# A change to a kernel

A Trainium2 kernel in raw Bass. Each change is traced through the code before it is run; then its result is given, and at the end why.

## The inputs

From the reference program:

~~~python
kernel_name = 'mk_decoder_postln_d1_seqx_r4_4f0264'
~~~

The reference program's inputs, by name, type and shape:

~~~text
x: float32 [1, 2048, 256]
ctx_1024: float32 [1, 1601, 256]
L0_attn_rotation_params: float32 [16, 16]
L0_attn_entangle_params: float32 [16, 16]
L0_xattn_Wq: float32 [256, 256]
L0_xattn_bq: float32 [256]
L0_xattn_Wk: float32 [256, 256]
L0_xattn_bk: float32 [256]
L0_xattn_Wv: float32 [256, 256]
L0_xattn_bv: float32 [256]
L0_xattn_Wo: float32 [256, 256]
L0_xattn_bo: float32 [256]
L0_ffn_weight_q: int8 [256, 256]
L0_ffn_weight_scale: float32 [256]
L0_ffn_bias: float32 [256]
~~~

## The kernel

This version passes the check below. Parts that the changes do not touch are left out, as marked.

~~~python
from contextlib import ExitStack
import math
import numpy as np
import concourse.bass as bass
from concourse import mybir
P = 128
F32 = mybir.dt.float32
F32R = mybir.dt.float32r
BF16 = mybir.dt.bfloat16
I8 = mybir.dt.int8
ALU = mybir.AluOpType
ACT = mybir.ActivationFunctionType
AX = mybir.AxisListType
L, D, H, DH = 2048, 256, 16, 16
NT = L // P
LC = 1601
NCT = (LC + P - 1) // P
CT = D // P
ROWS = 3 * DH
KROWS = ROWS + 2
GROUP = 64
RING = 3
UNITS = 16
AHEAD = 21
EX_RING = 3
FILL_USES = 2 * AHEAD + 1
CHUNK = 512
NF = 9
EPS = 1e-5
TOPK = int(2 * math.log(L))
NEG = -3.0e38
ROUND = 1.5 * 2.0 ** 23
C1, S1, R2 = math.cos(math.pi / 8), math.sin(math.pi / 8), math.sqrt(0.5)
K_PARTS = [(0, 0), (16, 1), (32, 0)]
Q_PARTS = [(0, 0), (16, 0), (32, 1)]
LOADS = 2 * (len(K_PARTS) + len(Q_PARTS))
LATE_LOADS = 8
RAW_HEADS = 2
RAW_ROWS = GROUP + KROWS
def tables():
    f1 = np.arange(NF)
    a, b = np.arange(P), np.arange(P)
    ang = 2 * np.pi * ((a[:, None, None] * (f1[None, :, None] + 16 * b[None, None, :])) % L) / L
    c, s = np.cos(ang), np.sin(ang)
    t1 = np.stack([c, s, -s], axis=2)
    t2 = np.stack([c.transpose(2, 1, 0), s.transpose(2, 1, 0)], axis=2)
    wt = np.where((f1 == 0) | (f1 == 8), 1.0, 2.0)
    ang16 = 2 * np.pi * ((f1[:, None] * np.arange(16)[None, :]) % 16) / 16
    w16 = np.stack([np.cos(ang16), -np.sin(ang16)], 1) * wt[:, None, None] / (L * D)
    e16 = np.stack([np.cos(ang16), np.sin(ang16)], 1) * wt[:, None, None] / L
    sgn = np.where(a < 64, 1.0, -1.0)
    f = np.float32
    part, row = np.arange(P) % GROUP // DH, np.zeros((P, 8))
    k_low, q_low = (np.isin(part, [o // DH for o, m in parts if m]) for parts in (K_PARTS, Q_PARTS))
    used = part < 3
    for n, (low, by) in enumerate(((q_low, DH ** -0.5), (k_low, 1.0))):
        row[:, 2 * n] = np.where(low, by, -by) * used
        row[:, 2 * n + 1] = by * low
    row[:, 6] = np.where(used, 0.0, -1.0)
    return {
        "tab_rows": row.astype(f), "tab_ones": np.ones((1, L), f),
        "tab_fwd": t1.astype(f), "tab_inv": t2.astype(f),
        "tab_w16": np.ascontiguousarray(w16.reshape(18, 16)).astype(f),
        "tab_e16": np.ascontiguousarray(e16.transpose(2, 0, 1).reshape(16, 18)).astype(f),
        "tab_sign": np.stack([sgn, -sgn], 1).astype(f),
        "tab_block": np.concatenate([np.kron(np.eye(16), np.ones((1, 16))), np.ones((16, P))], 1).astype(f),
        "tab_ident": np.eye(P).astype(f),
    }
def decoder_layer(nc, A, out):
    ctx = ExitStack()
    base = (nc.sbuf_base + 31) // 32 * 32
    KB = 1024
    names = [0]
    def sb(off, shape, dt=F32):
        names[0] += 1
        return nc.alloc_sbuf_tensor_at(f"t{names[0]}", shape, dt, offset=base + off)
    O_X, O_Y, O_KV, O_KQ = 0, 16 * KB, 32 * KB, 64 * KB
    O_SP, O_P, O_OSB, O_V = 88 * KB, 120 * KB, 136 * KB, 140 * KB
    O_T1, O_T2, O_FR, O_S, O_RING = 146 * KB, 160 * KB, 170 * KB, 186 * KB, 191 * KB + 768
    class Region:
        def __init__(self, at, end):
            self.at, self.end = at, end
        def __call__(self, shape, dt=F32):
            size = int(np.prod(shape[1:])) * {F32: 4, F32R: 4, BF16: 2, I8: 1}[dt]
            t = sb(self.at, shape, dt)
            self.at += (size + 31) // 32 * 32
            assert self.at <= self.end, (self.at, self.end)
            return t
    xT = sb(O_FR, [P, CT, L])
    high_r = [[sb(at + 8 * KB * n, [P, L], F32R) for n in range(2)] for at in (O_SP, O_T1)]
    high = [[t[:, :].bitcast(F32) for t in ts] for ts in high_r]
    low = [sb(O_SP + 16 * KB + 8 * KB * n, [P, L]) for n in range(2)]
    raws = sb(O_P, [P, RAW_HEADS, L])
    raw = [raws[0:RAW_ROWS, h, :] for h in range(RAW_HEADS)]
    ctxT = sb(O_T1, [P, CT, LC])
    weights = sb(O_T2, [P, 4 * CT, D])
    wkT, wqT, wvT, wo = (weights[:, CT * n:CT * n + CT, :] for n in range(4))
    sum_junk = sb(O_V + 2 * KB, [P, LC], BF16)
    bias_b = sb(O_V, [P, 2 * D])
    bias_row = sb(O_T2 + 8 * KB, [1, 2 * D])
    ab = sb(O_OSB, [P, CT, 2 * D])
    x_sb = sb(O_X, [P, NT, D])
    y_sb = x_sb
    k_ring = [sb(o, [P, L], F32R) for o in (O_KQ, O_KQ + 16 * KB, O_RING)]
    q_ring = [sb(o, [P, L], F32R) for o in (O_KQ + 8 * KB, O_Y, O_RING + 8 * KB)]
    probs = [sb(O_P + 2 * KB * n, [P, CHUNK]) for n in range(8)]
    o_sb = [sb(O_OSB + 2 * KB * n, [P, CHUNK]) for n in range(2)]
    v_ring = [sb(O_Y + 8 * KB + 2 * KB * b, [P, NT, 32]) for b in range(RING)]
    kv = sb(O_KV, [P, NT, 2 * D])
# ... lines 110 to 112 left out
    mid = Region(O_FR, O_FR + 16 * KB)
    attn = [sb(O_V + KB * b, [P, NT, DH]) for b in range(RING)]
    bo_b, ws_b, fb_b = mid([P, D]), mid([P, D]), mid([P, D])
    wffn_int8, wffn = mid([P, CT, D], I8), mid([P, CT, D], BF16)
# ... lines 117 to 123 left out
    stats = mid([P, NT, 2, 6])
    amax, xscale, xinv = mid([P, NT]), mid([P, NT]), mid([P, NT])
    top, wsum, nmax = mid([16, 16]), mid([16, 1]), mid([16, 1])
    wrec_b = mid([P, 1])
    small = Region(O_S, O_RING)
    ident, identb = small([P, P]), small([P, P], BF16)
    cols = small([P, 5 * CT])
    rotc, entc, bqc, bkc, bvc = (cols[:, CT * n:CT * n + CT] for n in range(5))
    ones_row = small([1, P])
    head_cols, row_cols, coef = small([P, RAW_HEADS, 5 * CT]), small([P, 8]), small([P, 4, RAW_HEADS])
    rotq = small([P, CT])
    mx, negm = small([P, 2, NT, 2]), small([P, NT])
    mT, recip = small([2 * NT, P]), small([P, 2, 4, 4])
    msplit = small([P, 8, NT])
    msplit_high = msplit[:, 0, :].bitcast(F32R)
    csum, gvec, bb, extra = small([P, CT]), small([P, CT]), small([1, 1]), small([1, 1])
    assert base + O_RING + 16 * KB <= 229344
    x1 = sb(O_X, [P, NT, D])
    spec = sb(O_KV, [P, NF, 5, D])
    gtab = sb(O_KV + 46 * KB, [P, NF, 2, P])
    y1 = sb(O_P, [P, 16, D])
    scr1 = sb(O_Y, [P, 16, D])
    junk = sb(O_OSB + 8 * KB, [P, 2, D])
    c_marked = [sb(O_X + 512 * n, [16, P]) for n in range(3)]
    cand, own, keep, bar, picked = (sb(O_X + 2 * KB + 64 * n, [16, 16]) for n in range(5))
    spread, all_marked, flags = (sb(O_X + (3 + n) * KB, [16, 16, 16]) for n in range(3))
    all_rest = sb(O_X + 6 * KB, [16, 16, 16])
    gtmp = sb(O_OSB, [P, 2, 2, P])
    c_big = sb(O_OSB, [P, 8, D])
    z = sb(O_SP, [P, NF, 2, D])
    zs_a, zs_b = sb(O_SP + 18 * KB, [P, 14, D]), sb(O_X, [P, 16, D])
    x2 = sb(O_Y, [P, NT, D])
    x2b = sb(O_KV, [P, NT, D])
    TILE_OF = [0, 8] + [t for n in range(1, 8) for t in (n, 16 - n)]
    GROUPS = 4
# ... lines 159 to 163 left out
    x3 = sb(O_X, [P, NT, D])
    ps = ctx.enter_context(nc.psum_tensor("ps", [P, 8, CHUNK], F32))
    mx_ps = [ps[:, 0:2, :], ps[:, 2:4, :]]
    LEFT = H * UNITS
    LAST_MAX = LEFT - AHEAD - 1
    WIDE_FROM = 4 * (LAST_MAX + 3)
    WIDE_RING = (1, 2, 3, 4, 5, 6)
    def ex_at(e):
        return WIDE_RING[(e - WIDE_FROM) % len(WIDE_RING)] if e >= WIDE_FROM else 4 + e % EX_RING
    def ex_bank(e):
        return ps[:, ex_at(e), :]
    def ex_before(e):
        for n in range(e - 1, max(e - 8, -1), -1):
            if ex_at(n) == ex_at(e):
                return n
        return None
# ... lines 180 to 182 left out
    ks = nc.dram_tensor("k_parts", [2, D, L], F32, kind="Internal").ap()
    qs = nc.dram_tensor("q_parts", [2, D, L], F32, kind="Internal").ap()
    sems = {}
    def S(name):
        if name not in sems:
            sems[name] = ctx.enter_context(nc.semaphore(name))
        return sems[name]
    HALF = L // 2
    LAST_USES = FILL_USES + 2 + 2 * LAST_MAX + (LAST_MAX + UNITS - 12) // UNITS + LAST_MAX // UNITS
    CTX_BANKS = (4, 5, 7)
    V_BANK = (1, 2, 3, 0, 1, 2, 5, 6, 3)
# ... lines 194 to 196 left out
    SLOT_R = {0: 0, 8: 1, 4: 2, 2: 4, 6: 5, 1: 8, 7: 9, 3: 10, 5: 11}
    SLOT_I = {4: 3, 2: 6, 6: 7, 1: 12, 7: 13, 3: 14, 5: 15}
    X_ORDER = [0, 8, 4, 1, 7, 3, 5, 2, 6]
    F_ORDER = [0, 8, 4, 2, 6, 1, 7, 3, 5]
    slot = [zs_a[:, n, :] for n in range(14)] + [zs_b[:, n, :] for n in range(16)]
    F1, F2, G1, G3, SA1, SA2, SB1, SB2 = slot[22:30]
    O = {4: c_big[:, 4, :], 1: y1[:, 4, :], 2: y1[:, 5, :], 3: y1[:, 6, :], 5: y1[:, 7, :], 6: y1[:, 8, :], 7: y1[:, 9, :]}
    SD = c_big[:, 5, :]
    block = ctx.enter_context(nc.Block())
    def load(sp, b, h):
        for r in (0, GROUP):
            for o, m in K_PARTS:
                sp.dma_start(k_ring[b][r + o:r + o + DH, :].bitcast(F32), ks[m, bass.ds(h * DH, DH), :])\
                  .then_inc(kq_loaded[b], 16)
            for o, m in Q_PARTS:
                sp.dma_start(q_ring[b][r + o:r + o + DH, :].bitcast(F32), qs[m, bass.ds(h * DH, DH), :])\
                  .then_inc(kq_loaded[b], 16)
    def mT_uses(h):
        before = min(h * UNITS + 11, LEFT - AHEAD - 1)
        return FILL_USES + 2 + 2 * before + 2 * h + 1
    def rows(sp, b, uses):
        sp.wait_ge(S("mx_free"), uses + 2)
        for r in (0, GROUP):
            sp.dma_start(q_ring[b][r + ROWS:r + KROWS, :].bitcast(F32).rearrange("p (t i) -> p t i", i=P), mT[:, :])\
              .then_inc(m_rows[b], 16)
    @block.sync
    def _(sp):
        def raw_rows(h, r, name):
            x3 = A["xT"][h * DH:(h + 1) * DH, r].unsqueeze(0).broadcast_to([3, DH, r.stop - r.start])
            for at in (0, GROUP):
                sp.dma_start(raws[at:at + ROWS, h, r], x3).then_inc(S(name), 16)
        raw_rows(0, slice(0, HALF), "raw0_in0")
        ones = A["tab_ones"].unsqueeze(1)
        sp.dma_start(raws[ROWS:GROUP, :, :], ones.broadcast_to([DH, RAW_HEADS, L])).then_inc(S("pads_in"), 16)
        sp.dma_start(raws[GROUP + ROWS:RAW_ROWS, :, :], ones.broadcast_to([KROWS - ROWS, RAW_HEADS, L]))\
          .then_inc(S("pads_in"), 16)
        raw_rows(0, slice(HALF, L), "raw0_in1")
        sp.dma_start(weights[:, :, :], A["weights"].rearrange("(g p) n -> p g n", p=P)).then_inc(S("weights_in"), 16)
        raw_rows(1, slice(0, L), "raw1_in")
        sp.dma_start(ctxT[:, :, :], A["ctxT"].rearrange("(c p) t -> p c t", p=P)).then_inc(S("ctx_in"), 16)
        for c in range(CT):
            sp.dma_start(xT[:, c, :], A["xT"][c * P:(c + 1) * P, :]).then_inc(S(f"xT_in{c}"), 16)
        x_v = A["x"].rearrange("(n p) c -> p n c", p=P)
        for i in range(4):
            sp.dma_start(x_sb[:, 4 * i:4 * i + 4, :], x_v[:, 4 * i:4 * i + 4, :]).then_inc(S("x_in"), 16)
        def send_parts(c):
            sp.wait_ge(S("high_ready"), 2 * c + 2)
            for m, tiles in enumerate((high[c], low)):
                if m:
                    sp.wait_ge(S("low_ready"), 2 * c + 2)
                sp.dma_start(qs[m, c * P:(c + 1) * P, :], tiles[0][:, :]).then_inc(parts_out[c], 16)
                sp.dma_start(ks[m, c * P:(c + 1) * P, :], tiles[1][:, :]).then_inc(parts_out[c], 16)
# ... lines 249 to 259 left out
        assert len(late) + 1 == LATE_LOADS
        sp.wait_ge(S("kv_ps"), NCT)
        sp.wait_ge(S("csum_ready"), CT)
        sp.wait_ge(parts_out[1], 64)
# ... lines 264 to 273 left out
        for k in range(GROUPS):
# ... lines 275 to 277 left out
            tiles = sorted(TILE_OF[4 * k:4 * k + 4])
            while tiles:
                n = 2 if len(tiles) > 1 and tiles[1] == tiles[0] + 1 else 1
                r = slice(tiles[0], tiles[0] + n)
                sp.dma_start(o_v[:, r, :], x3[:, r, :]).then_inc(S("stored"), 16)
                stores, tiles = stores + 1, tiles[n:]
        sp.wait_ge(S("stored"), 16 * stores)
    @block.tensor
    def _(pe):
        pe.sem_inc(S("quads_done"), 2)
        def fold(n):
            if n == 0:
                pe.wait_ge(S("weights_in"), 16)
                pe.wait_ge(S("cols_in"), 16)
            c = n % CT
            if n < 8:
                e, half = n // 4, n // 2 % 2
                wl, wr = ((wkT, wqT), (wvT, wo))[half]
                pe.matmul(ps[:, 4 + e, half * D:(half + 1) * D], wl[:, c, e * P:(e + 1) * P], wr[:, c, :],
                          start=(c == 0), stop=(c == CT - 1))
            elif n < 12:
                half = n // 2 % 2
                bl, wr = ((bkc, wqT), (bvc, wo))[half]
                pe.matmul(ps[0:1, 7, half * D:(half + 1) * D], bl[:, c:c + 1], wr[:, c, :],
                          start=(c == 0), stop=(c == CT - 1))
            elif n < 16:
                e = n // 2 % 2
                pe.matmul(ps[:, 6, e:e + 1], wkT[:, c, e * P:(e + 1) * P], bqc[:, c:c + 1],
                          start=(c == 0), stop=(c == CT - 1))
            else:
                last = pe.matmul(ps[0:1, 6, 4:5], bkc[:, c:c + 1], bqc[:, c:c + 1],
                                 start=(c == 0), stop=(c == CT - 1))
                if c == CT - 1:
                    last.then_inc(S("fold_ps"), 1)
        def context(n):
            t, half, c = n // 4, n // 2 % 2, n % 2
            if n == 0:
                pe.wait_ge(S("ctx_in"), 16)
                pe.wait_ge(S("ones_set"), 1)
                pe.wait_ge(S("fold_sb"), 5)
                pe.matmul(ps[:, 6, :], ones_row[0:1, :], bias_row[0:1, :], start=True, stop=True)\
                  .then_inc(S("fold_ps"), 1)
            if n % 4 == 0 and t >= 3:
                pe.wait_ge(S("kv_sb"), t - 2)
            m = min(P, LC - t * P)
            last = pe.matmul(ps[0:m, CTX_BANKS[t % 3], half * D:(half + 1) * D], ctxT[:, c, t * P:t * P + m],
                             ab[:, c, half * D:(half + 1) * D], start=(c == 0), stop=(c == CT - 1))
            if n % 4 == 3:
                last.then_inc(S("kv_ps"), 1)
        def maxima(b, half, tile, use, slot):
            pe.wait_ge(S("mx_free"), use + 1)
            for n in range(2):
                k0, r = half * 1024 + n * CHUNK, slice(n * GROUP, n * GROUP + ROWS)
                last = pe.matmul(mx_ps[slot][:, n, :], q_ring[b][r, tile * P:(tile + 1) * P],
                                 k_ring[b][r, k0:k0 + CHUNK], start=True, stop=True)
            last.then_inc(S("mx_ready"), 1)
        def turn_maxima(h, use, slot, late=False):
            pe.wait_ge(S("split_ready"), h + 1)
            pe.wait_ge(S("mx_free"), use + (2 if late else 1))
            pe.transpose(mt_ps[slot], msplit[:, :, :].rearrange("p m t -> p (m t)"), ident[:, :])\
              .then_inc(S("mx_ready"), 1)
        def scores(n, c):
            h, j, e = n // UNITS, n % UNITS, 4 * n + c
            b = h % RING
            if j == 0 and c == 0:
                pe.wait_ge(m_rows[b], h // RING * 32 + 32)
            if ex_before(e) is not None:
                pe.wait_ge(S("probs_ready"), ex_before(e) + EX_RING + 1)
            elif e >= WIDE_FROM:
                pe.wait_ge(S("mx_free"), LAST_USES + 2)
            r = slice(c % 2 * GROUP, c % 2 * GROUP + KROWS)
            pe.matmul(ex_bank(e), k_ring[b][r, j * P:(j + 1) * P],
                      q_ring[b][r, c * CHUNK:(c + 1) * CHUNK], start=True, stop=True).then_inc(S("scores_ready"), 1)
        def values(n):
            h, j = n // UNITS, n % UNITS
            if j == 0:
                pe.wait_ge(S("o_copied"), h + 1)
                pe.wait_ge(S("v_ready"), h + 1)
            pe.wait_ge(S("probs_ready"), 4 * n + 4 + EX_RING)
            for c in range(4):
                last = pe.matmul(o_ps[32 * c:32 * c + 32, :], v_ring[h % RING][:, j, :],
                                 probs[4 * (n % 2) + c][:, :], start=(j == 0), stop=(j == UNITS - 1))
            last.then_inc(S("quads_done"), 1)
        def turn_out(h, bank, use, slot, late=False):
            pe.wait_ge(S("o_copied"), h + 2)
            pe.wait_ge(S("mx_free"), use + (2 if late else 1))
            for s in range(4):
                last = pe.transpose(mx_ps[slot][:, 0, s * P:(s + 1) * P], o_sb[bank][:, s * P:(s + 1) * P], ident[:, :])
            last.then_inc(S("mx_ready"), 1)
        done, FIRST = 0, 12
        use = 0
        for step in range(2 * AHEAD):
            g, half = step // 2, step % 2
            if step == 0:
                pe.wait_ge(S("first_parts"), 2)
            elif step == 1:
                pe.wait_ge(S("first_parts"), 3)
            elif step == UNITS:
                pe.wait_ge(S("first_parts"), 4)
            if g == UNITS and half == 0:
                pe.wait_ge(S("second_parts"), 2)
            if g == UNITS + 1 and half == 0:
                pe.wait_ge(S("consts_in"), 32)
                turn_maxima(0, use, use % 2)
                use += 1
            maxima(g // UNITS, half, g % UNITS, use, use % 2)
            use += 1
            if 3 <= step < 9:
                for n in range(3 * (step - 3), 3 * (step - 3) + 3):
                    fold(n)
            while step >= FIRST and done < 4 * NCT and done * (2 * UNITS + 2 - FIRST) < (step + 1 - FIRST) * 4 * NCT:
                context(done)
                done += 1
            if step == 2 * AHEAD - 3:
                pe.wait_ge(S("fold_sb"), 6)
                pe.wait_ge(S("kv_sb"), NCT)
                for c in range(EX_RING):
                    scores(0, c)
            elif step == 2 * AHEAD - 2:
                scores(0, 3)
        pe.wait_ge(S("v_set"), RING)
# ... lines 399 to 402 left out
        for n in range(LEFT):
            h, j, g = n // UNITS, n % UNITS, n + AHEAD
            late = n > LAST_MAX
            mx_slot = lambda: 0 if late else use % 2
            mb = g // UNITS % RING
            values(n)
            if more(n + 1):
                scores(n + 1, 3)
            if j == 12 and more(n + UNITS):
                turn_maxima(h + 1, use, mx_slot(), late)
                use += 1
            if more(g):
                if g % UNITS == 0:
                    pe.wait_ge(kq_loaded[mb], (g // UNITS // RING + (1 if mb >= RAW_HEADS else 0)) * (16 * LOADS))
                maxima(mb, 0, g % UNITS, use, mx_slot())
                use += 1
# ... lines 419 to 431 left out
        all_uses = use + 1
        def forward(src, cols, f, re, im):
            yr = src[:, SLOT_R[f], cols]
            odd = f not in (0, 8)
            pe.matmul(re, tab_fwd[:, f, 0, :], yr, start=True, stop=not odd)
            if odd:
                pe.matmul(re, tab_fwd[:, f, 2, :], src[:, SLOT_I[f], cols], start=False, stop=True)
            last = pe.matmul(im, tab_fwd[:, f, 1, :], yr, start=True, stop=not odd)
            if odd:
                last = pe.matmul(im, tab_fwd[:, f, 0, :], src[:, SLOT_I[f], cols], start=False, stop=True)
            return last
# ... lines 443 to 455 left out
        def values_dft(n, bank):
            f = F_ORDER[n]
            forward(kvy, slice(D, 2 * D), f, ps[:, bank, 0:D], ps[:, bank, D:2 * D]).then_inc(S("vf_ps"), 1)
# ... lines 459 to 484 left out
        pe.matmul(o, tab_inv[:, 0, 0, :], rj[:, :, 0:2], start=True, stop=False)
        pe.matmul(o, tab_inv[:, 0, 1, :], rj[:, :, 2:4], start=False, stop=True).then_inc(S("u_ps"), 1)
        pe.wait_ge(S("u_sb"), 1)
        pe.transpose(ps[0:18, 1, 0:P], u_sb[:, :], ident[:, :]).then_inc(S("u_ps"), 1)
        pe.wait_ge(S("u_sb"), 2)
        pe.matmul(ps[0:16, 2, 0:P], w16[:, :], uT[:, :], start=True, stop=True).then_inc(S("corr_ps"), 1)
        values_dft(6, V_BANK[6])
        pe.wait_ge(S("cand_spread"), 1)
        pe.matmul(ps[0:16, 4, 0:2 * P], ones16[0:16, 0:16], spread[:, :, :].rearrange("p b j -> p (b j)"),
                  start=True, stop=True).then_inc(S("cand_all"), 1)
        values_dft(7, V_BANK[7])
        values_dft(8, V_BANK[8])
        pe.wait_ge(S("w_ready"), 1)
        pe.matmul(ps[:, 7, 0:1], ones16[0:16, :], wsum[0:16, :], start=True, stop=True).then_inc(S("wsum_ps"), 1)
        pe.matmul(ps[:, 0, 0:18], w_tiles[:, :], e16[:, :], start=True, stop=True).then_inc(S("h_ps"), 1)
        pe.wait_ge(S("h_sb"), 4)
        o = ps[:, 1, 0:18].rearrange("p (f m) -> p f m", m=2)
        pe.matmul(o, tab_fwd[:, 0, 0, :], hh[:, :, 0:2], start=True, stop=False)
        pe.matmul(o, tab_fwd[:, 0, 1, :], hh[:, :, 2:4], start=False, stop=True).then_inc(S("h_ps"), 1)
        pe.wait_ge(S("vf_sb"), 2 * NF)
        for n, f in enumerate(F_ORDER):
# ... lines 506 to 510 left out
            if f in (0, 8):
                pe.matmul(o, gtab[:, f, 0, :], spec[:, f, 2, :], start=True, stop=False)
                last = pe.matmul(o, gtab[:, f, 1, :], spec[:, f, 3, :], start=False, stop=True)
            else:
                pe.matmul(o, gtab[:, f, 0, :], spec[:, f, 2:4, :].rearrange("p a c -> p (a c)"), start=True, stop=False)
                last = pe.matmul(o, gtab[:, f, 1, :], spec[:, f, 3:5, :].rearrange("p a c -> p (a c)"),
                                 start=False, stop=True)
            last.then_inc(S("z_ps"), 1)
        pe.wait_ge(S("wffn_ready"), 1)
# ... lines 520 to 532 left out
                for c in range(CT):
                    last = pe.matmul(ps[:, 4 + 2 * (k % 2) + n // 2, n % 2 * D:(n % 2 + 1) * D],
                                     xqT[:, 4 * k + n, c * P:(c + 1) * P], wffn[:, c, :],
                                     start=(c == 0), stop=(c == CT - 1))
            last.then_inc(S("ffn_ps"), 1)
    @block.scalar
    def _(act):
        act.sem_inc(S("probs_ready"), EX_RING)
        act.sem_inc(S("o_copied"), 1)
        act.dma_start(row_cols[:, :], A["tab_rows"]).then_inc(S("head_cols_in"), 16)
        act.wait_ge(S("head_cols_set"), 1)
        for h in range(RAW_HEADS):
            for at in (0, GROUP):
                act.dma_start(head_cols[at:at + ROWS, h, :],
                              A["cols"][h * DH:(h + 1) * DH, :].unsqueeze(0).broadcast_to([3, DH, 5 * CT]))\
                   .then_inc(S("head_cols_in"), 16)
        act.dma_start(cols[:, :], A["cols"]).then_inc(S("cols_in"), 16)
        act.dma_start(ident[:, :], A["tab_ident"]).then_inc(S("consts_in"), 16)
        act.wait_ge(S("coef_ready"), 4)
        act.wait_ge(S("pads_in"), 32)
        for n in range(4):
            r = slice(n // 2 * HALF, n // 2 * HALF + HALF)
            act.wait_ge(S(f"raw0_in{n // 2}"), 32)
            ring, m = ((k_ring, 2), (q_ring, 0))[n % 2]
            act.activation(ring[0][0:RAW_ROWS, r], raw[0][:, r], ACT.Copy,
                           scale=coef[0:RAW_ROWS, m, 0:1]).then_inc(S("first_high"), 1)
        act.wait_ge(S("raw1_in"), 32)
        for ring, m in ((k_ring, 2), (q_ring, 0)):
            act.activation(ring[1][0:RAW_ROWS, :], raw[1], ACT.Copy,
                           scale=coef[0:RAW_ROWS, m, 1:2]).then_inc(S("second_high"), 1)
        def take_high(c):
            act.wait_ge(S(f"xT_in{c}"), 16)
            act.wait_ge(S("rotq_ready"), 1)
            for kq, by in enumerate((rotq, entc)):
                act.activation(high_r[c][kq][:, :], xT[:, c, :], ACT.Copy, scale=by[:, c:c + 1])\
                   .then_inc(S("high_ready"), 1)
        act.wait_ge(S("fold_ps"), 1)
        act.activation(bias_row[0:1, :], ps[0:1, 7, :], ACT.Copy).then_inc(S("fold_sb"), 1)
        for e in range(CT):
            act.activation(ab[:, e, :], ps[:, 4 + e, :], ACT.Copy).then_inc(S("fold_sb"), 1)
        act.activation(gvec[:, :], ps[:, 6, 0:2], ACT.Copy).then_inc(S("fold_sb"), 1)
        act.activation(bb[0:1, :], ps[0:1, 6, 4:5], ACT.Copy).then_inc(S("fold_sb"), 1)
        act.wait_ge(S("fold_ps"), 2)
        act.activation(bias_b[:, :], ps[:, 6, :], ACT.Copy).then_inc(S("fold_sb"), 1)
        act.wait_ge(S("consts_in"), 16)
        act.activation(identb[:, :], ident[:, :], ACT.Copy).then_inc(S("consts_in"), 16)
        for t in range(NCT):
            if t == 3:
                take_high(0)
            if t == 9:
                act.wait_ge(S("ctx_in"), 16)
                for c in range(CT):
                    if c:
                        act.wait_ge(S("csum_ready"), c)
                    act.activation(sum_junk[:, :], ctxT[:, c, :], ACT.Copy, accum_out=csum[:, c:c + 1])\
                       .then_inc(S("csum_ready"), 1)
            act.wait_ge(S("kv_ps"), t + 1)
            if t == NCT - 1:
                act.wait_ge(S("kv_zero"), 1)
            n = min(P, LC - t * P)
            act.activation(kv[0:n, t, :], ps[0:n, CTX_BANKS[t % 3], :], ACT.Copy).then_inc(S("kv_sb"), 1)
        take_high(1)
        act.wait_ge(S("second_parts"), 2)
        def exps(n, r):
            if r == 0:
                act.wait_ge(S("quads_done"), n + 1)
            act.wait_ge(S("scores_ready"), 4 * n + r + 1)
            act.activation(probs[4 * (n % 2) + r][:, :], ex_bank(4 * n + r), ACT.Exp).then_inc(S("probs_ready"), 1)
        def copy_out(h, bank):
            act.wait_ge(S("quads_done"), (h + 1) * UNITS + 2)
            act.activation(o_sb[bank][:, :], o_ps, ACT.Copy).then_inc(S("o_copied"), 1)
        for n in range(LEFT):
            h, j = n // UNITS, n % UNITS
            for r in range(3):
                exps(n, r)
            if j == 0 and n:
                copy_out(h - 1, (h + 1) % 2)
            exps(n, 3)
        copy_out(H - 1, (H - 1) % 2)
        act.wait_ge(S("fold_ps"), 3)
        act.activation(extra[0:1, :], ps[0:1, 3, 0:1], ACT.Copy).then_inc(S("fold_sb"), 1)
        for n, f in enumerate(X_ORDER):
            act.wait_ge(S("kf_ps"), n + 1)
            act.activation(spec[:, f, 0:2, :], ps[:, n % 4, :].rearrange("p (a c) -> p a c", a=2), ACT.Copy)\
               .then_inc(S("kf_sb"), 1)
            if 1 <= n <= 4:
                g = n - 1
                act.wait_ge(S("nbias_ready"), g + 1)
                for t in (8 + 2 * g, 9 + 2 * g):
                    act.activation(x1[:, t, :], y_sb[:, t, :], ACT.Identity, bias=nbias[:, t:t + 1],
                                   scale=rstd[:, t:t + 1]).then_inc(S("x1_act"), 1)
        def values_spec(n):
            f, b = F_ORDER[n], V_BANK[n]
            act.wait_ge(S("vf_ps"), n + 1)
            act.activation(spec[:, f, 2:4, :], ps[:, b, :].rearrange("p (a c) -> p a c", a=2), ACT.Copy)\
               .then_inc(S("vf_sb"), 1)
            act.activation(spec[:, f, 4, :], ps[:, b, 0:D], ACT.Copy, scale=-1.0).then_inc(S("vf_sb"), 1)
        for n in range(6):
            values_spec(n)
        act.wait_ge(S("u_ps"), 2)
        act.activation(uT[:, :], ps[0:18, 1, 0:P], ACT.Copy).then_inc(S("u_sb"), 1)
        values_spec(6)
        values_spec(7)
# ... lines 636 to 644 left out
        def norm2(k, first, last):
            act.wait_ge(S("nbias2_ready"), k + 1)
            for n in range(4 * k + first, 4 * k + last):
                act.activation(x2[:, n, :], x2[:, n, :], ACT.Identity, bias=nbias[:, n:n + 1],
                               scale=rstd[:, n:n + 1]).then_inc(S("x2_ready"), 1)
        norm2(0, 0, 4)
        for k in range(GROUPS):
            g = slice(4 * k, 4 * k + 4)
            act.wait_ge(S("xinv_ready"), k + 1)
            for n in range(4 * k, 4 * k + 4):
                act.activation(xq[:, n % 4, :], x2[:, n, :], ACT.Copy, bias=ROUND, scale=xinv[:, n:n + 1])\
                   .then_inc(S("xq_ready"), 1)
            if k + 1 < GROUPS:
                norm2(k + 1, 0, 2)
            act.wait_ge(S("xqc_ready"), k + 1)
            act.activation(xqb[:, g, :], xqc[:, :, :], ACT.Copy, bias=-ROUND).then_inc(S("xqb_ready"), 1)
            if k + 1 < GROUPS - 1:
                norm2(k + 1, 2, 4)
            act.wait_ge(S("xqT_ps"), k + 1)
            act.activation(xqT[:, g, :], ps[:, k % 2, :].bitcast(BF16).rearrange("p (n c) -> p n c", n=4),
                           ACT.Copy).then_inc(S("xqT_sb"), 1)
        for n in range(NT - 2):
            if n % 4 == 0:
                act.wait_ge(S("nbias3_ready"), n // 4 + 1)
            act.activation(x3[:, TILE_OF[n], :], y3[:, n, :], ACT.Identity, bias=nbias[:, n:n + 1],
                           scale=rstd[:, n:n + 1]).then_inc(S("x3_ready"), 1)
    @block.gpsimd
    def _(pool):
        chain = [0]
        def link(ins):
            chain[0] += 1
            ins.then_inc(S("pool_chain"), 1)
            pool.wait_ge(S("pool_chain"), chain[0])
        def tt(o, a, b, op):
            return pool.tensor_tensor(o, a, b, op)
        def scaled(o, a, by):
            return pool.tensor_scalar(o, a, by, None, ALU.mult)
        pool.memset(ones_row[:, :], 1.0).then_inc(S("ones_set"), 1)
        pool.memset(kv[:, NCT - 1:NT, :], 0.0).then_inc(S("kv_zero"), 1)
        pool.memset(k_ring[2][:, :].bitcast(F32), 1.0).then_inc(S("k_ones"), 1)
        for b in range(RING):
            pool.memset(v_ring[b][:, :, 16:17], 1.0)
            pool.memset(v_ring[b][:, :, 17:32], 0.0).then_inc(S("v_set"), 1)
        def scaled_twice(o, a, by):
            return pool.tensor_scalar(o, a, by, 1.0, ALU.mult, ALU.mult)
        pool.wait_ge(S("first_parts"), 4)
        pool.wait_ge(S("second_high"), 2)
        link(scaled_twice(raw[0], raw[1], coef[0:RAW_ROWS, 3, 1:2]))
        link(scaled_twice(raw[1], raw[1], coef[0:RAW_ROWS, 1, 1:2]))
        for ring, t in ((k_ring, raw[0]), (q_ring, raw[1])):
            o = ring[1][0:RAW_ROWS, :]
            tt(o, t, o.bitcast(F32), ALU.subtract).then_inc(S("second_parts"), 1)
        def take_low(c):
            pool.wait_ge(S(f"xT_in{c}"), 16)
            pool.wait_ge(S("rotq_ready"), 1)
            if c:
                pool.wait_ge(parts_out[c - 1], 64)
            for kq, by in enumerate((rotq, entc)):
                link(scaled_twice(low[kq][:, :], xT[:, c, :], by[:, c:c + 1]))
                pool.wait_ge(S("high_ready"), 2 * c + kq + 1)
                tt(low[kq][:, :], low[kq][:, :], high[c][kq][:, :], ALU.subtract).then_inc(S("low_ready"), 1)
        pool.wait_ge(S("x_in"), 64)
        def take_values(h):
            if h >= RING:
                pool.wait_ge(S("quads_done"), (h - RING + 1) * UNITS + 2)
            pool.tensor_copy(v_ring[h % RING][:, :, 0:DH], x_sb[:, :, h * DH:(h + 1) * DH]).then_inc(S("v_ready"), 1)
        def residual(h):
            pool.wait_ge(S("attn_ready"), h + 2)
            tt(y_sb[:, :, h * DH:(h + 1) * DH], attn[h % RING][:, :, :], x_sb[:, :, h * DH:(h + 1) * DH], ALU.add)\
                .then_inc(S("attn_used"), 1)
        def even_side(x, y, s):
            link(tt(s[:, 0:4, :], y[:, 0:4, :], y[:, 4:8, :], ALU.add))
            link(tt(s[:, 4:8, :], y[:, 0:4, :], y[:, 4:8, :], ALU.subtract))
            link(tt(s[:, 8:10, :], s[:, 0:2, :], s[:, 2:4, :], ALU.add))
            link(tt(y[:, 2:4, :], s[:, 0:2, :], s[:, 2:4, :], ALU.subtract))
            link(tt(y[:, 0, :], s[:, 8, :], s[:, 9, :], ALU.add))
            link(tt(y[:, 1, :], s[:, 8, :], s[:, 9, :], ALU.subtract))
            link(tt(s[:, 8, :], s[:, 5, :], s[:, 7, :], ALU.subtract))
            link(tt(s[:, 9, :], s[:, 5, :], s[:, 7, :], ALU.add))
# ... lines 724 to 772 left out
        take_low(1)
        pool.wait_ge(S("kv_sb"), NCT)
        for t in range(NCT):
            n = min(P, LC - t * P)
# ... lines 777 to 788 left out
        def difference(g):
            a, b = slice(2 * g, 2 * g + 2), slice(8 + 2 * g, 10 + 2 * g)
            pool.wait_ge(S("x1_dve"), g + 1)
            pool.wait_ge(S("x1_act"), 2 * g + 2)
            tt(y1[:, b, :], x1[:, a, :], x1[:, b, :], ALU.subtract).then_inc(S("y1_diff"), 1)
# ... lines 794 to 813 left out
        Z = lambda f: z[:, f, 1, :]
# ... lines 815 to 829 left out
        def inverse_roots(k, name):
            g = slice(4 * k, 4 * k + 4)
            pool.wait_ge(S(name), k + 1)
            link(pool.tensor_scalar(rstd[:, g], mv[:, g, 1], EPS, None, ALU.add))
            tt(rstd[:, g], rstd[:, g], expo[:, g], ALU.pow).then_inc(S(name + "_root"), 1)
        inverse_roots(0, "var2")
        inverse_roots(1, "var2")
        def with_bias(k):
            g = slice(4 * k, 4 * k + 4)
            pool.wait_ge(S("x2_ready"), min(4 * k + 4, NT - 2))
            if k == GROUPS - 1:
                pool.wait_ge(S("x2_last"), 2)
            tt(x2b[:, g, :], x2[:, g, :], fb_b[:, :].unsqueeze(1).broadcast_to([P, 4, D]), ALU.add)\
                .then_inc(S("x2b_ready"), 1)
        def add_x2(k):
            g = slice(4 * k, 4 * k + 4)
            pool.wait_ge(S("x2b_ready"), k + 1)
            pool.wait_ge(S("y3_made"), 4 * k + 4)
            tt(y3[:, g, :], y3[:, g, :], x2b[:, g, :], ALU.add).then_inc(S("y3_ready"), 1)
# ... lines 849 to 858 left out
    @block.vector
    def _(dve):
        chain = [0]
        def link(ins):
            chain[0] += 1
            ins.then_inc(S("dve_chain"), 1)
            dve.wait_ge(S("dve_chain"), chain[0])
        dve.sem_inc(S("mx_free"), 2)
        dve.sem_inc(S("attn_ready"), 1)
        dve.memset(head_cols[:, :, :], 0.0).then_inc(S("head_cols_set"), 1)
        dve.memset(msplit[:, 2:8, :], 0.0)
        dve.wait_ge(S("head_cols_in"), 16 * (1 + 2 * RAW_HEADS))
        for m in range(4):
            dve.tensor_scalar(coef[:, m, :], head_cols[:, :, m // 2 * CT], row_cols[:, m:m + 1], row_cols[:, 4 + m:5 + m],
                              ALU.mult, ALU.add).then_inc(S("coef_ready"), 1)
        dve.wait_ge(S("coef_ready"), 4)
        def first_low(n):
            r = slice(n // 2 * HALF, n // 2 * HALF + HALF)
            ring, m = ((k_ring, 3), (q_ring, 1))[n % 2]
            o = ring[0][0:RAW_ROWS, r]
            dve.wait_ge(S("first_high"), n + 1)
            dve.scalar_tensor_tensor(o, raw[0][:, r], coef[0:RAW_ROWS, m, 0:1], o.bitcast(F32),
                                     ALU.mult, ALU.subtract).then_inc(S("first_parts"), 1)
        for n in range(3):
            first_low(n)
        def reduce_max(half, g, use, slot):
            dve.wait_ge(S("mx_ready"), use + 1)
            dve.tensor_reduce(mx[:, g // UNITS % 2, g % UNITS, half:half + 1], mx_ps[slot], AX.XY, ALU.max).then_inc(S("mx_free"), 1)
        def negate(h, parity, used):
            dve.wait_ge(S("mx_free"), used + 2)
            dve.tensor_reduce(negm[:, :], mx[:, parity, :, :], AX.X, ALU.max, negate=True).then_inc(S("split_chain"), 1)
            dve.wait_ge(S("split_chain"), h * 2 + 1)
            dve.tensor_copy(msplit_high, negm[:, :]).then_inc(S("split_chain"), 1)
        def split(h):
            dve.wait_ge(S("split_chain"), h * 2 + 2)
            dve.tensor_tensor(msplit[:, 1, :], negm[:, :], msplit[:, 0, :], ALU.subtract)\
               .then_inc(S("split_ready"), 1)
        def copy_turned(use, slot):
            dve.wait_ge(S("mx_ready"), use + 1)
            dve.tensor_copy(mT[:, :], mt_ps[slot][0:2 * NT, :]).then_inc(S("mx_free"), 1)
        def normalise(b, h, bank, use, slot):
            dve.wait_ge(S("mx_ready"), use + 1)
            dve.reciprocal(recip[:, bank, :, :], out_t[slot][:, :, :, 16]).then_inc(S("recip_ready"), 1)
            dve.wait_ge(S("recip_ready"), h + 1)
            dve.wait_ge(S("attn_used"), h + 1)
            dve.tensor_tensor(attn[b][:, :, :].rearrange("p (c s) d -> p s c d", s=4), out_t[slot][:, :, :, 0:DH],
                              recip[:, bank, :, :].unsqueeze(3).broadcast_to([P, 4, 4, DH]), ALU.mult)\
               .then_inc(S("attn_ready"), 1)
            dve.wait_ge(S("attn_ready"), h + 2)
            dve.sem_inc(S("mx_free"), 1)
        use = 0
        for g in range(AHEAD):
            if g == 1:
                first_low(3)
            if g == 2:
                dve.wait_ge(S("cols_in"), 16)
                dve.tensor_scalar(rotq[:, :], rotc, float(DH) ** -0.5, None, ALU.mult).then_inc(S("rotq_ready"), 1)
            if g == UNITS + 1:
                copy_turned(use, use % 2)
# ... lines 918 to 952 left out
        def moments(src, tiles, name):
            for t in tiles:
                last = dve.bn_stats(stats[:, t, 0, :], src[:, t, :])
            link(last)
            for t in tiles:
                last = dve.bn_aggr(mv[:, t, :], stats[:, t, 0, :])
            last.then_inc(S(name), 1)
        def norm(dst, src, t):
            return dve.tensor_scalar(dst[:, t, :], src[:, t, :], mv[:, t, 0:1], rstd[:, t:t + 1],
                                     ALU.subtract, ALU.mult)
        dve.wait_ge(S("attn_used"), H + RING)
        y, s = y1, scr1
        def ln1_moments(g):
            tiles = (2 * g, 2 * g + 1, 2 * g + 8, 2 * g + 9)
            for t in tiles:
                last = dve.bn_stats(stats[:, t, 1, :], y_sb[:, t, D - DH:D])
            link(last)
            for t in tiles:
                last = dve.bn_aggr(mv[:, t, :], stats[:, t, :, :].rearrange("p a b -> p (a b)"))
            last.then_inc(S("var1"), 1)
        def ln1_norm(g):
            dve.wait_ge(S("var1_root"), g + 1)
            dve.wait_ge(S("var1"), g + 1)
            r = slice(8 + 2 * g, 10 + 2 * g)
            dve.scalar_tensor_tensor(nbias[:, r], mv[:, r, 0], -1.0, rstd[:, r], ALU.mult, ALU.mult)\
               .then_inc(S("nbias_ready"), 1)
            norm(x1, y_sb, 2 * g)
            norm(x1, y_sb, 2 * g + 1).then_inc(S("x1_dve"), 1)
        def ln1_sums(g):
            dve.wait_ge(S("x1_dve"), g + 1)
            dve.wait_ge(S("x1_act"), 2 * g + 2)
            a, b = slice(2 * g, 2 * g + 2), slice(8 + 2 * g, 10 + 2 * g)
            dve.tensor_tensor(y[:, a, :], x1[:, a, :], x1[:, b, :], ALU.add).then_inc(S("y1_sum"), 1)
        def second_stage(n):
            a, b = slice(2 * n, 2 * n + 2), slice(4 + 2 * n, 6 + 2 * n)
            dve.wait_ge(S("y1_sum"), 3 + n)
            dve.tensor_tensor(s[:, a, :], y[:, a, :], y[:, b, :], ALU.add)
            dve.tensor_tensor(s[:, b, :], y[:, a, :], y[:, b, :], ALU.subtract).then_inc(S("cd_ready"), 1)
# ... lines 991 to 1008 left out
        link(last)
        def stt(o, a, by, b, op):
            return dve.scalar_tensor_tensor(o, a, by, b, ALU.mult, op)
        g0 = junk[:, 0, :]
# ... lines 1013 to 1060 left out
        dve.tensor_copy(rj[:, :, 0], ri[:, :, 0]).then_inc(S("rj_ready"), 1)
        dve.tensor_scalar(rj[:, :, 1], ri[:, :, 1], sign[:, 1:2], None, ALU.mult).then_inc(S("rj_ready"), 1)
        dve.tensor_scalar(rj[:, :, 2], ri[:, :, 1], sign[:, 0:1], None, ALU.mult).then_inc(S("rj_ready"), 1)
        dve.tensor_copy(rj[:, :, 3], ri[:, :, 0]).then_inc(S("rj_ready"), 1)
        dve.tensor_copy(wffn[:, :, :], wffn_int8[:, :, :]).then_inc(S("wffn_ready"), 1)
# ... lines 1066 to 1084 left out
        link(dve.max(top[:, 0:8], every))
        dve.tensor_scalar(nmax[:, :], top[:, 0:1], -1.0, None, ALU.mult).then_inc(S("nmax_ready"), 1)
        link(dve.match_replace(flat(all_rest), top[:, 0:8], every, NEG))
        link(dve.max(top[:, 8:16], flat(all_rest)))
# ... lines 1089 to 1112 left out
        dve.tensor_copy(hf[:, :, 0:2], hp2).then_inc(S("hf_sb"), 1)
        dve.tensor_scalar(hf[:, :, 2], hp2[:, :, 1], -1.0, None, ALU.mult).then_inc(S("hf_sb"), 1)
        dve.wait_ge(S("hf_sb"), 2)
        for n, f in enumerate(F_ORDER):
# ... lines 1117 to 1119 left out
        def take(n):
            f = F_ORDER[n]
            dve.wait_ge(S("z_ps"), n + 1)
            r, i = SLOT_R[f], SLOT_I.get(f)
            o = ps[:, 2 + n % 6, :]
            if i is None:
                ins = stt(z[:, f, 0, :], y1[:, r, :], 1.0 / 16, o[:, 0:D], ALU.add)
            else:
                ins = stt(z[:, f, :, :], y1[:, r:i + 1:i - r, :], 1.0 / 8, o.rearrange("p (a c) -> p a c", a=2), ALU.add)
            ins.then_inc(S("z_sb"), 1)
        C = lambda f: z[:, f, 0, :]
        tt = lambda o, a, b, op: dve.tensor_tensor(o, a, b, op)
        E = slot[0:9]
# ... lines 1133 to 1188 left out
        def group_out(k):
            for n in range(2 * k, 2 * k + 2):
                if n == 0:
                    dve.tensor_copy(x2[:, 0, :], E[0])
                    last = dve.tensor_copy(x2[:, 1, :], E[8])
                else:
                    tt(x2[:, 2 * n, :], E[n], O[n], ALU.add)
                    last = tt(x2[:, 2 * n + 1, :], E[n], O[n], ALU.subtract)
            link(last)
            moments(x2, range(4 * k, 4 * k + 4), "var2")
        def negated_mean(k, name, done):
            g = slice(4 * k, 4 * k + 4)
            dve.wait_ge(S(name), k + 1)
            dve.wait_ge(S(name + "_root"), k + 1)
            dve.scalar_tensor_tensor(nbias[:, g], mv[:, g, 0], -1.0, rstd[:, g], ALU.mult, ALU.mult)\
               .then_inc(S(done), 1)
        def scale_out(k):
            dve.wait_ge(S("ffn_ps"), k + 1)
            for n in range(4):
                t = 4 * k + n
                dve.scalar_tensor_tensor(y3[:, t, :], ps[:, 4 + 2 * (k % 2) + n // 2, n % 2 * D:(n % 2 + 1) * D],
                                         xscale[:, t:t + 1], ws_b[:, :], ALU.mult, ALU.mult)\
                   .then_inc(S("y3_made"), 1)
        def moments3(k):
            dve.wait_ge(S("y3_ready"), k + 1)
            moments(y3, range(4 * k, 4 * k + 4), "var3")
# ... lines 1215 to 1256 left out
def kernel(**inputs):
    import concourse.bacc as bacc
    from concourse.bass_utils import run_bass_kernel_spmd
    a = {k: np.asarray(v) for k, v in inputs.items()}
    def cols(v):
        return np.ascontiguousarray(v.reshape(CT, P).T)
    def rows_of(v):
        return np.ascontiguousarray(np.broadcast_to(v[None, :], (P, v.shape[0])))
# ... lines 1265 to 1275 left out
    handles = {k: nc.dram_tensor(k, v.shape, mybir.dt.from_np(v.dtype), kind="ExternalInput").ap()
               for k, v in arrays.items()}
    result = nc.dram_tensor("layer_out", [L, D], F32, kind="ExternalOutput").ap()
# ... lines 1279 to 1282 left out
~~~

## The check

Each version is built for the chip and then run in the instruction-level simulator with its race detector on. The run must end, and the outputs must be finite and agree with the reference within bounds. A version can fail by a data race, a semaphore race, a deadlock, NaN or inf, wrong values, a read of memory that it has not written, or a refusal by the build. The simulator fills memory that was never written with NaN and refuses most reads of bytes that still belong to an earlier tile. The race detector takes semaphore waits and drains, with what follows from them, as order. Queue order serves between TensorE's matmuls and transposes, except in the row-tile case below; on another engine it does not order a compute instruction's write after an earlier compute instruction's read, whatever the distance. It also counts as data races, when nothing orders them, two engines on one PSUM bank and 32-partition quadrant, reads included; two matmuls from different row tiles of one tiling mode into one bank and quadrant; and two Pool instructions in which different Q7 cores both read or both write the same 16 partitions, the cores being counted from each operand's start partition. A wait on an engine's compute instruction covers its earlier compute instructions. Most reads of SBUF or PSUM bytes last written under another tensor's name are refused, padding included.

## Change 1, to the kernel above

~~~diff
--- before.py
+++ after.py
@@ -57,8 +57,10 @@
         row[:, 2 * n] = np.where(low, by, -by) * used
         row[:, 2 * n + 1] = by * low
     row[:, 6] = np.where(used, 0.0, -1.0)
+    at = np.arange(RAW_ROWS)
+    pick = [(a[:, None] == h * DH + at % DH) * used[None, :RAW_ROWS] for h in range(RAW_HEADS)]
     return {
-        "tab_rows": row.astype(f), "tab_ones": np.ones((1, L), f),
+        "tab_rows": np.concatenate([row, *pick], 1).astype(f),
         "tab_fwd": t1.astype(f), "tab_inv": t2.astype(f),
         "tab_w16": np.ascontiguousarray(w16.reshape(18, 16)).astype(f),
         "tab_e16": np.ascontiguousarray(e16.transpose(2, 0, 1).reshape(16, 18)).astype(f),
@@ -90,6 +92,9 @@
     high_r = [[sb(at + 8 * KB * n, [P, L], F32R) for n in range(2)] for at in (O_SP, O_T1)]
     high = [[t[:, :].bitcast(F32) for t in ts] for ts in high_r]
     low = [sb(O_SP + 16 * KB + 8 * KB * n, [P, L]) for n in range(2)]
+    rows_pick = sb(O_OSB, [P, 8 + RAW_HEADS * RAW_ROWS])
+    row_cols = rows_pick[:, 0:8]
+    pick = rows_pick[:, 8:8 + RAW_HEADS * RAW_ROWS].rearrange("p (h r) -> p h r", h=RAW_HEADS)
     raws = sb(O_P, [P, RAW_HEADS, L])
     raw = [raws[0:RAW_ROWS, h, :] for h in range(RAW_HEADS)]
     ctxT = sb(O_T1, [P, CT, LC])
@@ -130,7 +135,7 @@
     cols = small([P, 5 * CT])
     rotc, entc, bqc, bkc, bvc = (cols[:, CT * n:CT * n + CT] for n in range(5))
     ones_row = small([1, P])
-    head_cols, row_cols, coef = small([P, RAW_HEADS, 5 * CT]), small([P, 8]), small([P, 4, RAW_HEADS])
+    coef = small([P, 4, RAW_HEADS])
     rotq = small([P, CT])
     mx, negm = small([P, 2, NT, 2]), small([P, NT])
     mT, recip = small([2 * NT, P]), small([P, 2, 4, 4])
@@ -222,18 +227,18 @@
     @block.sync
     def _(sp):
         def raw_rows(h, r, name):
-            x3 = A["xT"][h * DH:(h + 1) * DH, r].unsqueeze(0).broadcast_to([3, DH, r.stop - r.start])
-            for at in (0, GROUP):
-                sp.dma_start(raws[at:at + ROWS, h, r], x3).then_inc(S(name), 16)
+            for m in range(3):
+                if m == 2:
+                    sp.wait_ge(S("pads_set"), h + 1)
+                    sp.wait_ge(S("pads_set_high"), h + 1)
+                for at in (0, GROUP):
+                    sp.dma_start(raws[at + m * DH:at + m * DH + DH, h, r], A["xT"][h * DH:(h + 1) * DH, r])\
+                      .then_inc(S(name), 16)
         raw_rows(0, slice(0, HALF), "raw0_in0")
-        ones = A["tab_ones"].unsqueeze(1)
-        sp.dma_start(raws[ROWS:GROUP, :, :], ones.broadcast_to([DH, RAW_HEADS, L])).then_inc(S("pads_in"), 16)
-        sp.dma_start(raws[GROUP + ROWS:RAW_ROWS, :, :], ones.broadcast_to([KROWS - ROWS, RAW_HEADS, L]))\
-          .then_inc(S("pads_in"), 16)
         raw_rows(0, slice(HALF, L), "raw0_in1")
         sp.dma_start(weights[:, :, :], A["weights"].rearrange("(g p) n -> p g n", p=P)).then_inc(S("weights_in"), 16)
+        sp.dma_start(ctxT[:, :, :], A["ctxT"].rearrange("(c p) t -> p c t", p=P)).then_inc(S("ctx_in"), 16)
         raw_rows(1, slice(0, L), "raw1_in")
-        sp.dma_start(ctxT[:, :, :], A["ctxT"].rearrange("(c p) t -> p c t", p=P)).then_inc(S("ctx_in"), 16)
         for c in range(CT):
             sp.dma_start(xT[:, c, :], A["xT"][c * P:(c + 1) * P, :]).then_inc(S(f"xT_in{c}"), 16)
         x_v = A["x"].rearrange("(n p) c -> p n c", p=P)
@@ -285,10 +290,14 @@
     @block.tensor
     def _(pe):
         pe.sem_inc(S("quads_done"), 2)
+        pe.wait_ge(S("rows_in"), 16)
+        pe.wait_ge(S("cols_in"), 16)
+        for h in range(RAW_HEADS):
+            last = pe.matmul(ps[0:RAW_ROWS, 4, 16 * h:16 * h + 5 * CT], pick[:, h, :], cols[:, :], start=True, stop=True)
+        last.then_inc(S("head_cols_ps"), 1)
         def fold(n):
             if n == 0:
                 pe.wait_ge(S("weights_in"), 16)
-                pe.wait_ge(S("cols_in"), 16)
             c = n % CT
             if n < 8:
                 e, half = n // 4, n // 2 % 2
@@ -310,19 +319,19 @@
                 if c == CT - 1:
                     last.then_inc(S("fold_ps"), 1)
         def context(n):
-            t, half, c = n // 4, n // 2 % 2, n % 2
+            t, c = n // CT, n % CT
             if n == 0:
                 pe.wait_ge(S("ctx_in"), 16)
                 pe.wait_ge(S("ones_set"), 1)
                 pe.wait_ge(S("fold_sb"), 5)
                 pe.matmul(ps[:, 6, :], ones_row[0:1, :], bias_row[0:1, :], start=True, stop=True)\
                   .then_inc(S("fold_ps"), 1)
-            if n % 4 == 0 and t >= 3:
+            if c == 0 and t >= 3:
                 pe.wait_ge(S("kv_sb"), t - 2)
             m = min(P, LC - t * P)
-            last = pe.matmul(ps[0:m, CTX_BANKS[t % 3], half * D:(half + 1) * D], ctxT[:, c, t * P:t * P + m],
-                             ab[:, c, half * D:(half + 1) * D], start=(c == 0), stop=(c == CT - 1))
-            if n % 4 == 3:
+            last = pe.matmul(ps[0:m, CTX_BANKS[t % 3], :], ctxT[:, c, t * P:t * P + m], ab[:, c, :],
+                             start=(c == 0), stop=(c == CT - 1))
+            if c == CT - 1:
                 last.then_inc(S("kv_ps"), 1)
         def maxima(b, half, tile, use, slot):
             pe.wait_ge(S("mx_free"), use + 1)
@@ -364,7 +373,7 @@
             for s in range(4):
                 last = pe.transpose(mx_ps[slot][:, 0, s * P:(s + 1) * P], o_sb[bank][:, s * P:(s + 1) * P], ident[:, :])
             last.then_inc(S("mx_ready"), 1)
-        done, FIRST = 0, 12
+        done, FIRST = 0, 8
         use = 0
         for step in range(2 * AHEAD):
             g, half = step // 2, step % 2
@@ -382,10 +391,10 @@
                 use += 1
             maxima(g // UNITS, half, g % UNITS, use, use % 2)
             use += 1
-            if 3 <= step < 9:
-                for n in range(3 * (step - 3), 3 * (step - 3) + 3):
+            if 2 <= step < 8:
+                for n in range(3 * (step - 2), 3 * (step - 2) + 3):
                     fold(n)
-            while step >= FIRST and done < 4 * NCT and done * (2 * UNITS + 2 - FIRST) < (step + 1 - FIRST) * 4 * NCT:
+            while step >= FIRST and done < CT * NCT and done * (2 * AHEAD - 4 - FIRST) < (step + 1 - FIRST) * CT * NCT:
                 context(done)
                 done += 1
             if step == 2 * AHEAD - 3:
@@ -539,27 +548,21 @@
     def _(act):
         act.sem_inc(S("probs_ready"), EX_RING)
         act.sem_inc(S("o_copied"), 1)
-        act.dma_start(row_cols[:, :], A["tab_rows"]).then_inc(S("head_cols_in"), 16)
-        act.wait_ge(S("head_cols_set"), 1)
-        for h in range(RAW_HEADS):
-            for at in (0, GROUP):
-                act.dma_start(head_cols[at:at + ROWS, h, :],
-                              A["cols"][h * DH:(h + 1) * DH, :].unsqueeze(0).broadcast_to([3, DH, 5 * CT]))\
-                   .then_inc(S("head_cols_in"), 16)
+        act.dma_start(rows_pick[:, :], A["tab_rows"]).then_inc(S("rows_in"), 16)
         act.dma_start(cols[:, :], A["cols"]).then_inc(S("cols_in"), 16)
         act.dma_start(ident[:, :], A["tab_ident"]).then_inc(S("consts_in"), 16)
         act.wait_ge(S("coef_ready"), 4)
-        act.wait_ge(S("pads_in"), 32)
         for n in range(4):
             r = slice(n // 2 * HALF, n // 2 * HALF + HALF)
-            act.wait_ge(S(f"raw0_in{n // 2}"), 32)
+            act.wait_ge(S(f"raw0_in{n // 2}"), 16 * 6)
             ring, m = ((k_ring, 2), (q_ring, 0))[n % 2]
             act.activation(ring[0][0:RAW_ROWS, r], raw[0][:, r], ACT.Copy,
                            scale=coef[0:RAW_ROWS, m, 0:1]).then_inc(S("first_high"), 1)
-        act.wait_ge(S("raw1_in"), 32)
-        for ring, m in ((k_ring, 2), (q_ring, 0)):
-            act.activation(ring[1][0:RAW_ROWS, :], raw[1], ACT.Copy,
-                           scale=coef[0:RAW_ROWS, m, 1:2]).then_inc(S("second_high"), 1)
+        def second_high():
+            act.wait_ge(S("raw1_in"), 16 * 6)
+            for ring, m in ((k_ring, 2), (q_ring, 0)):
+                act.activation(ring[1][0:RAW_ROWS, :], raw[1], ACT.Copy,
+                               scale=coef[0:RAW_ROWS, m, 1:2]).then_inc(S("second_high"), 1)
         def take_high(c):
             act.wait_ge(S(f"xT_in{c}"), 16)
             act.wait_ge(S("rotq_ready"), 1)
@@ -577,7 +580,9 @@
         act.wait_ge(S("consts_in"), 16)
         act.activation(identb[:, :], ident[:, :], ACT.Copy).then_inc(S("consts_in"), 16)
         for t in range(NCT):
-            if t == 3:
+            if t == 1:
+                second_high()
+            if t == 6:
                 take_high(0)
             if t == 9:
                 act.wait_ge(S("ctx_in"), 16)
@@ -679,6 +684,9 @@
             return pool.tensor_tensor(o, a, b, op)
         def scaled(o, a, by):
             return pool.tensor_scalar(o, a, by, None, ALU.mult)
+        for h in range(RAW_HEADS):
+            pool.memset(raws[GROUP + 32:P, h, :], 1.0).then_inc(S("pads_set_high"), 1)
+        pool.wait_ge(S("pads_set_high"), RAW_HEADS)
         pool.memset(ones_row[:, :], 1.0).then_inc(S("ones_set"), 1)
         pool.memset(kv[:, NCT - 1:NT, :], 0.0).then_inc(S("kv_zero"), 1)
         pool.memset(k_ring[2][:, :].bitcast(F32), 1.0).then_inc(S("k_ones"), 1)
@@ -865,11 +873,14 @@
             dve.wait_ge(S("dve_chain"), chain[0])
         dve.sem_inc(S("mx_free"), 2)
         dve.sem_inc(S("attn_ready"), 1)
-        dve.memset(head_cols[:, :, :], 0.0).then_inc(S("head_cols_set"), 1)
+        for h in range(RAW_HEADS):
+            dve.memset(raws[32:GROUP, h, :], 1.0).then_inc(S("pads_set"), 1)
         dve.memset(msplit[:, 2:8, :], 0.0)
-        dve.wait_ge(S("head_cols_in"), 16 * (1 + 2 * RAW_HEADS))
+        dve.wait_ge(S("head_cols_ps"), 1)
+        head_cols = ps[0:RAW_ROWS, 4, 0:16 * RAW_HEADS].rearrange("p (h n) -> p h n", h=RAW_HEADS)
         for m in range(4):
-            dve.tensor_scalar(coef[:, m, :], head_cols[:, :, m // 2 * CT], row_cols[:, m:m + 1], row_cols[:, 4 + m:5 + m],
+            by = row_cols[0:RAW_ROWS, :]
+            dve.tensor_scalar(coef[0:RAW_ROWS, m, :], head_cols[:, :, m // 2 * CT], by[:, m:m + 1], by[:, 4 + m:5 + m],
                               ALU.mult, ALU.add).then_inc(S("coef_ready"), 1)
         dve.wait_ge(S("coef_ready"), 4)
         def first_low(n):
~~~

### Trace

1. The diff, hunk by hunk.
 - `tables`: `tab_ones` goes; `tab_rows` grows to 8 + 2·114 = 236 columns with two `pick` matrices.
 - `rows_pick` is placed at O_OSB (944 bytes per partition); `row_cols` and `pick` become views of it.
 - `head_cols` and `row_cols` leave the small region.
 - SP: `raw_rows` becomes six 16-row DMAs with waits on `pads_set` and `pads_set_high`; the pad DMAs go; `ctxT` moves ahead of head 1's raw rows.
 - PE: pick matmuls into bank 4, `head_cols_ps`; the `cols_in` wait moves up.
 - `context`: one 512-column matmul per `c`. FIRST becomes 8, fold runs at steps 2..7, and the pacing formula changes.
 - ACT: one `rows_pick` load, waits of 96, `second_high` at t == 1, `take_high(0)` at t == 6.
 - Pool and DVE: pad memsets. DVE builds `coef` from PSUM.

2. Table shape. `a[:, None] == h * DH + at % DH` gives [128, 114]; `used[None, :RAW_ROWS]` gives [1, 114]. Concatenated with `row` [128, 8] this is [128, 236], and `rows_pick` is [P, 8 + 2*114]. The shapes match. Row r of group 0 or 64 picks `cols[16h + r % 16]`, which is what the old three-fold broadcast gave; an unused r has a zero column, as the old memset gave. `tab_ones` has no other printed use; the left-out lines are not guessed at.

3. Does `rows_pick` collide with `ab`, also at O_OSB? ACT writes `ab` after `act.wait_ge(S("coef_ready"), 4)`. The four `coef` instructions on DVE read `row_cols` and follow `head_cols_ps`, which is on the last pick matmul; PE had waited for `rows_in` 16. So the load, the PE reads and the DVE reads all precede the write of `ab`. `ab` is then read only under its own name. DVE has no direct `rows_in` wait, but PE's wait carries it.

4. Pick matmuls. lhsT is [128, 114], rhs `cols` [128, 10], out `ps[0:114, 4, 0:10]` and `[16:26]`. Both use `start=True`; per the Trainium skill's PSUM page, that clears status bits over the bank, not data, so head 0's columns survive head 1's start. DVE reads columns 0 and 16, or 2 and 18, all written. It takes one tensor from PSUM and two [114, 1] SBUF scalars, starting at partition 0, which is legal.

 `coef[0:114]` is written, and ACT, DVE and Pool all read `coef[0:RAW_ROWS]`.

5. Could the next write to bank 4 meet the DVE read? Fold n = 0 writes bank 4 at step 2. PE passed `first_parts` 2 at step 0, and `first_low` on DVE comes after `dve.wait_ge(S("coef_ready"), 4)`. The read is complete by then. Steps 0 and 1 write banks 0 to 3. Closed by the `first_parts` wait.

6. Pads. DVE sets rows 32..63, Pool 96..127, for each head. DMAs for m = 0, 1 touch rows 0..31 and 64..95, disjoint. The m = 2 DMAs touch 32..47 and 96..111 after both semaphores reach h + 1. Is a pad row such as 48 or 112 ordered before ACT's read? ACT waits for 16·6 = 96, the sum of all six DMAs on that semaphore, so the m = 2 DMAs have landed; those were issued after SP saw both memsets finish. For head 1 the thresholds are 2 and 2. Every row 0..113 is written under `raws`.

 DVE `first_low` follows `first_high`. Pool's later write of `raw[0]` follows `first_parts` 4 and `second_high` 2, covering ACT's and DVE's reads.

 Pool's memset starts at partition 96, so by start partition its cores differ from those of the later 114-row operation. `pool.wait_ge(S("pads_set_high"), RAW_HEADS)` orders the two, as the skill's GPSIMD page requires. Each pad semaphore has one incrementing engine.

7. Context. Output is `ps[0:m, bank, :]`, 512 fp32 = 2048 bytes, exactly one bank; the moving operand is 512 wide, as in the bias matmul. Tile 12 has m = 1601 − 1536 = 65. `kv_ps` rises once per tile, at c == 1, 13 times. Banks: t = 0 uses 4, t = 1 uses 5, t = 2 uses 7; ACT's reads of those are covered by `fold_sb` 5. t = 3 returns to bank 4 after `kv_sb` 1.

8. Pacing. The multiplier is 42 − 4 − 8 = 30. Step 8: done 0, 0 < 26, one context; then 30 < 26 fails. Step 9: 30 < 52, context 1, so `kv_ps` 1. Step 20: 330 < 338, context 11, so `kv_ps` 6. Step 37: 30·26 = 780, so 25 qualifies and done reaches 26. All 13 tiles are issued before step 39's `kv_sb` 13 wait. Fold covers steps 2..7 with n = 0..17, finishing before step 8.

9. Deadlock with the moved ACT work? Step 8 needs `fold_sb` 5, which ACT gives after `first_high` and `fold_ps` 1 at step 7. ACT t = 0 needs step 9. At t = 1 `second_high` needs only SP's loads, whose pad memsets wait on nothing. PE's step 32 needs `second_parts` 2: Pool needs `first_parts` 4, from DVE at g == 1, and `second_high` 2. All lie earlier. `take_high(0)` needs `kv_ps` 6 at step 20, `xT_in0`, and `rotq_ready` from DVE's g == 2. Pool takes `take_low` after `second_parts`, so its `high_ready` wait cannot hold PE's step 32. No cycle appears.

10. Late contexts: do steps 34..37 clash with `turn_maxima(0)` at step 34? The lines defining `mt_ps` are left out; the use-slot protocol shares slots with the maxima banks 0 to 3. The scores use banks 4 to 6 only after `kv_sb` 13.

11. Moved writes on ACT. `second_high` fills `k_ring[1]` (80..88 KB) and `q_ring[1]` (16..24 KB); `kv` is 32..64 KB and `v_ring` starts at 24 KB, so both are clear. `take_high(0)` fills 88..104 KB, also clear. `probs` over `raws` still follows `second_parts` 2.

 `take_high(1)` over `ctxT`: `kv_ps` 13 follows PE's `kv_sb` 10 wait, whose ACT copy comes after the sums at t == 9, so ACT's own read is covered.

12. Removed waits: `head_cols_set`, `head_cols_in` and `pads_in` are replaced by `head_cols_ps` and the pad chain. Fold's `cols_in` wait is met earlier on PE. The semaphore count rises by one net.

13. No fault found. The riskiest access is DVE's read of bank 4 before fold reuses it, closed by PE's `first_parts` wait; next are the pad rows, closed by the 96 count behind the SP waits. Residual doubt is in left-out lines. The forecast is that it passes.

Verdict before the run: it passes the check (chance of passing: 86 in 100).

### Result

The version passed the check. It also gave the right result on a Trainium2 chip.

## Why change 1 passed

A near version failed with a data race:

~~~text
RaceCondition: Serialization hazard (Pool instruction with Q7 core 0 writing SBUF partitions 96-111 then Pool instruction with Q7 core 6 writing SBUF partitions 96-111): the earlier instruction is Pool instruction #6 and engine Pool is only synchronized with Pool instructions through #4 when the current instruction issues; two Q7 cores both reading, or both writing, the same 16 SBUF partitions at the same time can corrupt data and hang the Pool engine (seen on trn2 hardware). Make the Pool engine wait for the earlier instruction's completion before it issues the current one.
Earlier instruction:
[cut]
~~~

From that version to this one:

~~~diff
--- before.py
+++ after.py
@@ -230,5 +230,6 @@
             for m in range(3):
                 if m == 2:
-                    sp.wait_ge(S("pads_set"), 2 * h + 2)
+                    sp.wait_ge(S("pads_set"), h + 1)
+                    sp.wait_ge(S("pads_set_high"), h + 1)
                 for at in (0, GROUP):
                     sp.dma_start(raws[at + m * DH:at + m * DH + DH, h, r], A["xT"][h * DH:(h + 1) * DH, r])\
@@ -685,5 +686,6 @@
             return pool.tensor_scalar(o, a, by, None, ALU.mult)
         for h in range(RAW_HEADS):
-            pool.memset(raws[GROUP + 32:P, h, :], 1.0).then_inc(S("pads_set"), 1)
+            pool.memset(raws[GROUP + 32:P, h, :], 1.0).then_inc(S("pads_set_high"), 1)
+        pool.wait_ge(S("pads_set_high"), RAW_HEADS)
         pool.memset(ones_row[:, :], 1.0).then_inc(S("ones_set"), 1)
         pool.memset(kv[:, NCT - 1:NT, :], 0.0).then_inc(S("kv_zero"), 1)
~~~

Rule, from the check and the near run's message: two Pool instructions in which different Q7 cores write the same 16 partitions need a completion wait or an explicit drain between them, even if their bytes differ. Cores are counted from the operand's start partition.

`pool.memset(raws[GROUP + 32:P, h, :], 1.0)` starts at partition 96, so core 0 writes 96-111. `pool.memset(kv[:, NCT - 1:NT, :], 0.0)` starts at 0, so core 6 writes 96-111. This is likely the pair in the message, which names cores 0 and 6, not tensors. The `ones_row` memset between them touches only partition 0. Queue order does not separate the cores.

The passing version waits `pool.wait_ge(S("pads_set_high"), RAW_HEADS)` after its two high memsets and before any full-height Pool instruction. The near version had no such wait.

There DVE and Pool also both raised `pads_set`, and SP waited for `2 * h + 2`. For h = 0 the value 2 could come from DVE's two increments alone. With `pads_set_high` split off, each semaphore has one incrementing engine, so each wait names definite memsets. That second weakness was not what the message reported.

The trace in hindsight. Step 6 decided it: it placed the memset at partition 96, saw that its cores differ from those of an operand starting at 0, and quoted the Pool wait. It named the later 114-row operation; the nearer partner is the `kv` memset.

Step 8 is false in "Step 37: 30·26 = 780, so 25 qualifies and done reaches 26". At step 36, 29·26 = 754 and 25·30 = 750, so context 25 issues there and `done` is already 26 at step 37. Step 10's "steps 34..37" should end at 36. Both conclusions stand.

Step 10 rested on the unprinted `mt_ps`; the pass settles that for this version in the simulator. Step 9's order of `take_low` needed no left-out line, because Pool defines `take_low` only after both `second_parts` increments, so every call comes after them.

To carry over. When a Pool memset is added on a partition range that does not start at 0, find the next Pool instruction over those partitions with another start and check for a completion wait or an explicit drain between them. Check too that a counted wait cannot be met by different sets of two engines' increments, as `2 * h + 2` could be for h = 0.
